# A change to a kernel

A Trainium2 kernel in raw Bass. Each change is traced through the code before it is run; then its result is given, and at the end why.

## The inputs

From the reference program:

~~~python
kernel_name = 'mk_macaron_d1_jaxref_r8_033e99'
~~~

The reference program's inputs, by name, type and shape:

~~~text
L0_attn_x: float32 [4, 1024, 128]
L0_attn_norm1_w: float32 [128]
L0_attn_in_proj_w: float32 [548, 128]
L0_attn_conv_w: float32 [288, 4]
L0_attn_conv_b: float32 [288]
L0_attn_A_log: float32 [4, 16]
L0_attn_dt_bias: float32 [4]
L0_attn_D: float32 [4]
L0_attn_out_proj_w: float32 [128, 256]
L0_attn_norm2_w: float32 [128]
L0_attn_gate_w: float32 [352, 128]
L0_attn_up_w: float32 [352, 128]
L0_attn_down_w: float32 [128, 352]
L0_ffn_sw1: float32 [128, 256]
L0_ffn_sw2: float32 [128, 256]
L0_ffn_sw3: float32 [256, 128]
L0_ffn_ew1: float32 [8, 128, 256]
L0_ffn_ew2: float32 [8, 128, 256]
L0_ffn_ew3: float32 [8, 256, 128]
L0_ffn_rw: float32 [128, 8]
L0_ffn_rb: float32 [8]
~~~

## The kernel

This version passes the check below. Parts that the changes do not touch are left out, as marked.

~~~python
import numpy as np
import concourse.bass as bass
from concourse import mybir
from contextlib import ExitStack
F32 = mybir.dt.float32
F32R = mybir.dt.float32r
U32 = mybir.dt.uint32
I16 = mybir.dt.int16
BF16 = mybir.dt.bfloat16
ALU = mybir.AluOpType
ACT = mybir.ActivationFunctionType
P = 128
TOK = 4096
BT = 512
NB = TOK // BT
TT = BT // P
HID = 256
NE = 8
NT = 2 * TOK // P + NE
NPAIR = NT // 2
STRIDE = TOK + P
DUMMY = NE * STRIDE
ROW = P + 2
XIN = 8
YRING = 4
GROUP = 16
EARLY = 5
# ... lines 28 to 52 left out
        self.eng, self.sem, self.per, self.turn, self.k = eng, sem, per, turn, 0
# ... lines 54 to 68 left out
def macaron(nc, A, out):
    ctx = ExitStack()
    with ctx:
# ... lines 72 to 80 left out
        ident = sb("ident", [P, P])
# ... lines 82 to 94 left out
        x_tiles = part(0, [P, XIN, ROW])
        xt_more = arena[:, used[0] - XIN * ROW:used[0] - XIN * ROW + 2 * BT].rearrange("p (a b) -> p a b", a=2)
        y_out = part(0, [P, YRING, 2, P])
        hid_t = part(0, [P, 2, BT])
# ... lines 99 to 121 left out
                arena[:, 0:NB * TT * 2 * P].rearrange("p (r t c) -> p r t c", r=NB, t=TT))
        xt = sb("xt", [P, 2, BT])
        xt_at = (xt[:, 0, :], xt[:, 1, :], xt_more[:, 0, :], xt_more[:, 1, :])
        xt_hi = sb("xt_hi", [P, 2, 2 * P], F32R)
        xt_lo = sb("xt_lo", [P, 2, 2 * P], F32R)
        silu_a = sb("silu_a", [P, 2, BT])
        hid = sb("hid", [P, 2, 2, BT])
        xr = sb("xr", [P, BT])
        logits = sb("logits", [P, TT, NE])
        top = sb("top", [P, TT, 8])
        top_i = sb("top_i", [P, TT, 8], U32)
        top_f = sb("top_f", [P, TT, 2])
        gap = sb("gap", [P, TOK // P])
        gap_tanh = sb("gap_tanh", [P, TOK // P])
        share = sb("share", [P, 2, TOK // P])
        hot = sb("hot", [P, 2, 2, TT * NE])
        chosen = sb("chosen", [P, 2, TT * NE], BF16)
        base = sb("base", [P, NB + 1, NE])
        place = sb("place", [P, TT * NE])
        placed = sb("placed", [P, 2 * TT, NE])
        pos_f = sb("pos_f", [P, 2 * TT])
        pos = sb("pos", [P, NB, 2 * TT], U32)
        pad_row = sb("pad_row", [P, NE], U32)
        small = sb("small", [P, 4, NE])
        tile_e = sb("tile_e", [P, NT])
        tile_w = sb("tile_w", [P, NT], U32)
        row_f = sb("row_f", [P, NT])
        row_at = sb("row_at", [P, NT], U32)
        dest = sb("dest", [P, NT], U32)
        ps_a = ps("ps_a", [P, 2, BT])
        ps_b = ps("ps_b", [P, 2, BT])
        ps_go = ps("ps_go", [P, 2, BT])
        ps_tr = ps("ps_tr", [P, 2, BT])
# ... lines 155 to 160 stand in the diff
        pow_in = sb("pow_in", [P, 3])
        w_tap = sb("w_tap", [P, TAPS, DI])
        w_bc = sb("w_bc", [P, 2 * DS])
        w_z = sb("w_z", [P, DI])
        w_dt = sb("w_dt", [P, P])[:, :]
        w_out = sb("w_out", [P, 2, P])
        w_gate = sb("w_gate", [P, FF])
        w_up = sb("w_up", [P, FF])
        w_down = sb("w_down", [P, FC, P])
        restart = sb("restart", [P, CB, CH], BF16)
        restart_small = sb("restart_small", [P, TT, CT])
        causal = sb("causal", [P, CT, NH, CH], BF16)
        own_head = sb("own_head", [P, DI])
        halo_zero = sb("halo_zero", [P, TAPS - 1])
        zt = part(1, [P, TAPS - 1 + BT])
        zn = part(1, [P, TT, P])
        us = sb("us", [P, 2, 2, BT])[:, :, :, :]
        zs = sb("zs", [P, 2, 2, BT])[:, :, :, :]
        t_all = part(1, [P, 6, BT])
        t_more = hid.rearrange("p a b c -> p (a b) c")
        t0, t1, t2, t3 = ((t_all[:, n, :], t_more[:, n, :]) for n in range(4))
        t4 = (t_all[:, 4, :], silu_a[:, 0, :])
        t5 = t_all[:, 5, :]
        t6 = (xt[:, 0, :], xt[:, 1, :])
        t7 = sb("t7", [P, BT])[:, :]
        hn = silu_a[:, 1, :].rearrange("p (t d) -> p t d", t=TT)
        taps_in = us.rearrange("p a b c -> p (a b c)")[:, 0:TAPS * (DI + 2 * DS)].rearrange("p (k c) -> p k c", k=TAPS)
        columns_in = zs.rearrange("p a b c -> p (a b c)")[:, 0:IN_COLS]
        cfs = part(1, [P, 2, BT])
        bf = sb("bf", [P, TT, CT * P])[:, :, :]
        cfx = sb("cfx", [P, TT, CT * NH * CH])[:, :, :]
        decay = sb("decay", [P, 2, TT, CT * CT + CT + 2])
# ... lines 193 to 226 left out
        banks = [pair[:, k, :] for pair in (ps_a, ps_b, ps_go, ps_tr) for k in range(2)]
# ... lines 228 to 244 left out
        scattered = sem("scattered")
        tile_in = [sem(f"tile_in{i}") for i in range(XIN)]
        y_stored = [sem(f"y_stored{i}") for i in range(YRING)]
# ... lines 248 to 261 left out
        logits_read = sem("logits_read")
# ... lines 263 to 268 left out
        rank_read = sem("rank_read")
# ... lines 270 to 280 left out
        hi_ready = sem("hi_ready")
        lo_ready = sem("lo_ready")
# ... lines 283 to 289 left out
        answer_ready = sem("answer_ready")
# ... lines 291 to 317 left out
        def after(eng, semaphore, value):
            if not (isinstance(value, int) and value <= 0):
                eng.wait_ge(semaphore, value)
# ... lines 321 to 323 left out
        def early(block):
            return block if block and SQ * block[0] + block[1] < EARLY else None
# ... lines 326 to 336 left out
        def _(sp):
# ... lines 338 to 369 left out
            for call in range(2):
# ... lines 371 to 377 left out
                sp.wait_ge(scattered, 16 * 2 * TOK // P * (call + 1))
                sp.wait_ge(b_ps_ready, 2 * NB * (call + 1))
                for i in range(NT):
                    if i and i % GROUP == 0:
                        at += list(table(mybir.EngineType.SP, row_at, i, min(GROUP, NT - i), DUMMY))
                    if i >= XIN:
                        sp.wait_ge(t_ps_ready, call * NPAIR + (i - XIN) // 2 + 1)
                        sp.wait_ge(dest_ready, call * NPAIR + (i - XIN) // 2 + 1)
                    sp.dma_start(x_tiles[:, i % XIN, :], xs[bass.ds(at[i], P), :]).then_inc(tile_in[i % XIN], 16)
                for r in range(YRING):
                    sp.wait_ge(y_stored[r], 32 * (NPAIR // YRING) * (call + 1))
# ... lines 389 to 551 left out
                do(dt_sum, at(-2))
                do(bc_spread, at(-3))
                do(route_scatter, early(at(-9)), 3)
                do(gated_output, at(-4), 0)
            in_order(body)
        def pool_route_const(pool):
            pool.iota(iota[:, :], pattern=[[0, TT], [1, NE]], base=0, channel_multiplier=0,
                      allow_small_or_imprecise_dtypes=True).then_inc(route_const, 1)
            pool.iota(rows[:, :, P + 1], pattern=[[2 * P, TOK // P]], base=0, channel_multiplier=2,
                      allow_small_or_imprecise_dtypes=True).then_inc(route_const, 1)
            pool.iota(region[:, :], pattern=[[STRIDE, NE]], base=0, channel_multiplier=0,
                      allow_small_or_imprecise_dtypes=True).then_inc(route_const, 1)
            pool.iota(base[:, 0, :], pattern=[[STRIDE, NE]], base=0, channel_multiplier=0,
                      allow_small_or_imprecise_dtypes=True).then_inc(route_const, 1)
            pool.iota(tile_iota[:, :], pattern=[[1, NT]], base=0, channel_multiplier=0,
                      allow_small_or_imprecise_dtypes=True).then_inc(route_const, 1)
            pool.iota(tile_row[:, :], pattern=[[P, NT]], base=0, channel_multiplier=0,
                      allow_small_or_imprecise_dtypes=True).then_inc(route_const, 1)
            pool.memset(fill[:, 0:P], 0.0).then_inc(route_const, 1)
            pool.memset(fill[:, P:P + 1], -1.0).then_inc(route_const, 1)
            pool.memset(fill[:, P + 1:P + 2], float(4 * TOK)).then_inc(route_const, 1)
            pool.memset(ones[:, :], 1.0).then_inc(rank_const, 1)
            pool.memset(earlier[:, :], 1.0).then_inc(rank_const, 1)
            pool.wait_ge(rank_const, 2)
            pool.affine_select(out=earlier[:, :], in_=earlier[:, :], compare_op=ALU.is_gt, fill=0.0, base=0,
                               pattern=[[1, P]], channel_multiplier=-1).then_inc(rank_const, 1)
        def pool_rstd(pool, own, turn, blocks=1):
            at = slice(turn % NB, turn % NB + blocks)
            pool.wait_ge(mv_ready, turn + blocks)
            own.step(pool.tensor_scalar(var_eps[:, at, :], mv[:, at, :, 1], LN_EPS, None, ALU.add))
            own.settle()
            pool.tensor_tensor(rstd[:, at, :], var_eps[:, at, :], minus_half[:, 0:blocks, :], ALU.pow).then_inc(rstd_ready, blocks)
        def pool_scatter(pool, turn, which=range(2 * TT)):
# ... lines 585 to 590 stand in the diff
            pool.wait_ge(combined, NB)
            pool.iota(rows[:, :, P + 1], pattern=[[2 * P, TOK // P]], base=0, channel_multiplier=2,
                      allow_small_or_imprecise_dtypes=True).then_inc(tokens_again, 1)
        def pool_answers(pool, call, p):
            pair = call * NPAIR + p
            pool.wait_ge(dest_ready, pair + 1)
            pool.wait_ge(answer_ready, pair + 1)
            for j in range(2):
                i = 2 * p + j
                pool.indirect_dma_start(ys, bass.IndirectOffsetOnAxis(dest[:, i:i + 1], 0),
                                        y_out[:, p % YRING, j, :], None, bounds_check=2 * TOK - 1,
                                        oob_is_err=False).then_inc(y_stored[p % YRING], 16)
        def pool_ffn(pool, own, call):
            if call == 0:
                pool_rstd(pool, own, 0)
                pool_route_const(pool)
                pool_rstd(pool, own, 1)
                for n in range(NB):
                    pool_scatter(pool, n)
                    if n == 0:
                        pool_rstd(pool, own, 2, 2)
                    if n == 1:
                        pool_rstd(pool, own, 4, 4)
                pool_clear_features(pool)
                pool_mixer_const(pool)
            else:
                for n in range(EARLY, NB):
                    pool_rstd(pool, own, NB + n)
                for n in range(EARLY, NB):
                    pool_scatter(pool, NB + n)
            for p in range(NPAIR):
                pool_answers(pool, call, p)
        @block.gpsimd
        def _(pool):
            own = Own(pool, own_pool)
            pool.memset(ident[:, :], 0.0).then_inc(ident_ready, 1)
            pool.memset(minus_half[:, :, :], -0.5).then_inc(ident_ready, 1)
            pool.wait_ge(ident_ready, 2)
            pool.affine_select(out=ident[:, :], in_=ident[:, :], compare_op=ALU.not_equal, fill=1.0, base=0,
# ... lines 630 to 633 left out
        def act_mixer_const(act):
            act.wait_ge(conv_in, 32)
            act.activation(w_dt.rearrange("p (h c) -> p h c", h=NH),
                           columns_in[:, IN_COLS - NH:].rearrange("p (h a) -> p h a", a=1).broadcast_to([P, NH, 2 * DS]),
                           ACT.Copy).then_inc(mixer_const_act, 1)
            act.activation(w_bc[:, :], columns_in[:, 2 * DI:2 * DI + 2 * DS], ACT.Copy).then_inc(mixer_const_act, 1)
        def act_mixer(act):
# ... lines 641 to 663 left out
            def zt_copy(b, q):
# ... lines 665 to 673 left out
                halo_own.step(act.activation(zt[:, 0:TAPS - 1], halo, ACT.Copy))
                halo_own.settle()
                halo_own.step(act.activation(zt[:, TAPS - 1:], pb["zt"], ACT.Copy, scale=col[:, C_NORM1:C_NORM1 + 1]))
# ... lines 677 to 687 left out
            def bc_copy(b, q):
# ... lines 689 to 691 left out
                act.activation(bc_raw[:, :], pb["bc"][:, 0:TAPS - 1 + P], ACT.Copy).then_inc(bc_raw_ready, 1)
# ... lines 693 to 709 left out
            def theta(b, q):
# ... lines 711 to 713 left out
                act.activation(t2[q], t1[q], ACT.Copy, scale=root_a[:, :])
# ... lines 715 to 735 left out
            def arctan(b, q):
# ... lines 737 to 739 left out
                act.activation(t2[q], t2[q], ACT.Copy, scale=float(1 / np.pi)).then_inc(turns_ready, 1)
# ... lines 741 to 748 left out
            def tm_copy(b, q, k):
# ... lines 750 to 753 left out
                act.activation(tm[:, k % 2, :], pb["tm"][k][:, 0:DI + P], ACT.Copy).then_inc(tm_ready, 1)
            def hnt_copy(b, q):
# ... lines 756 to 758 left out
                act.activation(hnt, pb["hnt"], ACT.Copy, scale=col[:, C_NORM2:C_NORM2 + 1]).then_inc(hnt_ready, 1)
# ... lines 760 to 765 left out
            def c_places(b, q):
# ... lines 767 to 770 left out
                for h in range(NH):
                    rows_of = slice(h * CH, (h + 1) * CH)
                    act.activation(cfx[rows_of].rearrange("p t (j h c) -> p t j h c", j=CT, h=NH)[:, :, :, h, :],
                                   t6[q][rows_of].rearrange("p (t j c) -> p t j c", t=TT, j=CT), ACT.Copy).then_inc(cfx_ready, 1)
# ... lines 775 to 800 left out
                do(dt_parts, at(-4))
                do(softplus_exp, at(-4))
                do(tm_copy, at(-6), 2)
                do(softplus_ln, at(-4))
                do(z_norm, at(-3))
                do(tm_copy, at(-6), 3)
                do(bc_copy, at(-4))
            in_order(body)
        def act_w_hi(act, e):
            act.wait_ge(experts_in[e // 4], 32)
            act.activation(up_hi[:, e, :], w_raw[:, e, :], ACT.Copy).then_inc(w_hi_ready, 1)
        def act_route_xt(act, n, answers):
            act.wait_ge(rx_ps_ready, n + 1)
            if n:
                act.wait_ge(logits_ps_ready, NB + n)
            act.activation(xr[:, :], answers, ACT.Copy).then_inc(rx_ready, 1)
        def act_xt(act, turn):
            act.wait_ge(xt_ps_ready, turn + 1)
            if turn >= 4:
                act.wait_ge(b_ps_ready, 2 * (turn - 3))
            act.activation(xt_at[turn % 4], ps_t, ACT.Copy).then_inc(xt_ready, 1)
        def act_silu(act, turn, k):
            step = 2 * turn + k
            act.wait_ge(a_ps_ready, step + 1)
            if step >= 2:
                act.wait_ge(hid_done, step - 1)
            act.activation(silu_a[:, k, :], ps_a[:, k, :], ACT.Silu).then_inc(silu_done, 1)
        def act_tanh(act, call):
            act.wait_ge(gap_ready, NB * (call + 1))
            act.activation(gap_tanh[:, :], gap[:, :], ACT.Tanh, scale=0.5).then_inc(tanh_ready, 1)
        def act_split(act, call, p):
            pair = call * NPAIR + p
# ... lines 833 to 839 stand in the diff
            if pair >= 2:
                act.wait_ge(hid_e_done, pair - 1)
            act.activation(silu_a[:, p % 2, :].rearrange("p (j h) -> p j h", j=2), ps_pair[p % 2][:, :, 0:HID],
                           ACT.Silu).then_inc(silu_e_done, 1)
        def act_hid_t(act, call, p):
            pair = call * NPAIR + p
            act.wait_ge(ht_ps_ready, pair + 1)
            if pair >= 2:
                act.wait_ge(y_ps_ready, pair - 1)
            act.activation(hid_t[:, p % 2, :], ps_d, ACT.Copy).then_inc(ht_ready, 1)
# ... lines 850 to 864 stand in the diff
            act_experts(act, 0)
        def act_ffn_again(act):
            act_xt(act, NB)
# ... lines 868 to 876 stand in the diff
        def act_experts(act, call):
            act_tanh(act, call)
            act_split(act, call, 0)
            act_split(act, call, 1)
            for p in range(-1, NPAIR):
                if p + 1 < NPAIR:
                    act_silu_e(act, call, p + 1)
                if p >= 0:
                    act_hid_t(act, call, p)
                if p + 3 < NPAIR:
                    act_split(act, call, p + 3)
        @block.scalar
        def _(act):
            act_ffn(act)
            act.wait_ge(mixer_const, MIXER_CONST)
            act_mixer(act)
            act_ffn_again(act)
        def dve_mixer_const(dve):
            dve.wait_ge(conv_in, 32)
            for k in range(TAPS):
                r = dve.tensor_tensor(w_tap[:, k, :], taps_in[:, k, 0:DI], columns_in[:, DI:2 * DI], ALU.mult)
            r.then_inc(mixer_const_dve, 1)
        def dve_mixer(dve, combine, ffn_own):
            own = Own(dve, own_dve_front)
            def step(instruction):
                own.step(instruction)
                own.settle()
            def chunks(t):
                return t.rearrange("p (c n) -> p c n", c=CB)
            def tile_chunks(t):
                return t.rearrange("p (t j c) -> p t j c", t=TT, j=CT)
            def flat(small):
# ... lines 909 to 1080 left out
            def route_rows(b, q):
                dve_norm(dve, NB + SQ * b + q)
            def route_choice(b, q):
                dve_route(dve, ffn_own, NB + SQ * b + q, pb["rl"])
            def route_places(b, q):
                dve_places(dve, ffn_own, NB + SQ * b + q, pb["rk"])
# ... lines 1087 to 1133 left out
        def dve_norm(dve, turn):
            dve.wait_ge(mv_ready, turn + 1)
            dve.wait_ge(rstd_ready, turn + 1)
            if turn == NB:
                dve.wait_ge(tokens_again, 1)
            for t in range(TT):
                at = turn % NB * TT + t
                r = dve.tensor_scalar(rows[:, at, 0:P], x[:, at, :], mv[:, turn % NB, t, 0:1], rstd[:, turn % NB, t:t + 1],
                                      ALU.subtract, ALU.mult)
            r.then_inc(rows_ready, 1)
        def dve_route(dve, own, turn, answers=ps_r):
            n = turn % NB
            dve.wait_ge(logits_ps_ready, turn + 1)
            dve.tensor_tensor(logits[:, :, :], answers[:, 0:TT * NE].rearrange("p (t e) -> p t e", t=TT),
                              rb[:, :].rearrange("p (a e) -> p a e", a=1).broadcast_to([P, TT, NE]),
                              ALU.add).then_inc(logits_read, 1)
            dve.wait_ge(logits_read, turn + 1)
            for t in range(TT):
                r = dve.max(top[:, t, :], logits[:, t, :])
            own.step(r)
            own.settle()
            for t in range(TT):
                r = dve.max_index(top_i[:, t, :], top[:, t, :], logits[:, t, :])
            own.step(r)
            dve.tensor_tensor(gap[:, block_tiles(n)], top[:, :, 0], top[:, :, 1], ALU.subtract).then_inc(gap_ready, 1)
            own.settle()
            own.step(dve.tensor_copy(top_f[:, :, :], top_i[:, :, 0:2]))
            own.step(dve.tensor_copy(rows[:, block_tiles(n), P], top_i[:, :, 0]))
            own.settle()
            shape = [P, 2, TT, NE]
            own.step(dve.tensor_tensor(hot[:, turn % 2, :, :].rearrange("p k (t e) -> p k t e", t=TT),
                                       iota[:, :].rearrange("p (a t e) -> p a t e", a=1, t=TT).broadcast_to(shape),
                                       top_f[:, :, :].rearrange("p t (k a) -> p k t a", a=1).broadcast_to(shape),
                                       ALU.is_equal))
            own.settle()
            dve.tensor_tensor(chosen[:, turn % 2, :], hot[:, turn % 2, 0, :], hot[:, turn % 2, 1, :],
                              ALU.add).then_inc(chosen_ready, 1)
        def dve_places(dve, own, turn, answers=ps_k):
            n = turn % NB
            dve.wait_ge(rank_ps_ready, turn + 1)
            own.step(dve.tensor_tensor(place[:, :].rearrange("p (t e) -> p t e", t=TT),
                                       answers[:, 0:TT * NE].rearrange("p (t e) -> p t e", t=TT),
                                       base[:, n:n + 1, :].broadcast_to([P, TT, NE]), ALU.add))
            dve.tensor_tensor(base[:, n + 1, :], base[:, n, :], answers[:, TT * NE:TT * NE + NE], ALU.add).then_inc(rank_read, 1)
            own.settle()
            own.step(dve.tensor_tensor(placed[:, :, :].rearrange("p (k t) e -> p k (t e)", k=2), hot[:, turn % 2, :, :],
                                       place[:, :].rearrange("p (a c) -> p a c", a=1).broadcast_to([P, 2, TT * NE]), ALU.mult))
            own.settle()
            own.step(dve.reduce_sum(pos_f[:, :], placed[:, :, :], axis=mybir.AxisListType.X))
            own.settle()
            dve.tensor_copy(pos[:, n, :], pos_f[:, :]).then_inc(pos_ready, 1)
        def dve_tiles(dve, own, call):
            dve.wait_ge(rank_read, NB * (call + 1))
# ... lines 1187 to 1195 left out
            own.step(dve.tensor_scalar(skip, steps, -float(P), float(STRIDE), ALU.mult, ALU.add))
            own.settle()
            shape = [P, NT, NE]
            own.step(dve.tensor_tensor(past, tile_iota[:, :].rearrange("p (t a) -> p t a", a=1).broadcast_to(shape),
                                       ends.rearrange("p (a e) -> p a e", a=1).broadcast_to(shape), ALU.is_ge))
            own.settle()
            own.step(dve.tensor_tensor(skipped, past, skip.rearrange("p (a e) -> p a e", a=1).broadcast_to(shape), ALU.mult))
            own.settle()
            own.step(dve.reduce_sum(row_f[:, :], skipped, axis=mybir.AxisListType.X))
            own.settle()
            own.step(dve.tensor_tensor(row_f[:, :], row_f[:, :], tile_row[:, :], ALU.add))
            own.settle()
            dve.tensor_scalar(row_at[:, :], row_f[:, :], float(DUMMY), None, ALU.min).then_inc(tiles_ready, 1)
            own.step(dve.reduce_sum(tile_e[:, :], past, axis=mybir.AxisListType.X))
            own.settle()
            dve.tensor_scalar(tile_w[:, :], tile_e[:, :], float(NE - 1), None, ALU.min).then_inc(which_ready, 1)
        def dve_hid(dve, turn, k):
            step = 2 * turn + k
            dve.wait_ge(silu_done, step + 1)
            dve.wait_ge(b_ps_ready, step + 1)
            if turn >= 2:
                dve.wait_ge(down_ps_ready, turn - 1)
            dve.tensor_tensor(hid[:, turn % 2, k, :], silu_a[:, k, :], ps_b[:, k, :], ALU.mult).then_inc(hid_done, 1)
        def dve_shared(dve, turn):
            n = turn % NB
            dve.wait_ge(down_ps_ready, turn + 1)
            dve.tensor_tensor(x[:, block_tiles(n), :], x[:, block_tiles(n), :],
                              ps_d.rearrange("p (t d) -> p t d", t=TT), ALU.add).then_inc(shared_added, 1)
        def dve_gates(dve, own, call):
            dve.wait_ge(tanh_ready, call + 1)
            own.step(dve.tensor_scalar(share[:, 0, :], gap_tanh[:, :], 0.25, 0.25, ALU.mult, ALU.add))
            own.step(dve.tensor_scalar(share[:, 1, :], gap_tanh[:, :], -0.25, 0.25, ALU.mult, ALU.add))
# ... lines 1228 to 1234 stand in the diff
                dve.wait_ge(tile_in[i % XIN], 16 * ((call * NT + i) // XIN + 1))
                r = dve.scalar_tensor_tensor(dest[:, i:i + 1], x_tiles[:, i % XIN, P:P + 1], tile_e[:, i:i + 1],
                                             x_tiles[:, i % XIN, P + 1:P + 2], ALU.not_equal, ALU.add)
            r.then_inc(dest_ready, 1)
        def dve_hid_e(dve, call, p):
            pair = call * NPAIR + p
            dve.wait_ge(silu_e_done, pair + 1)
            if pair >= 2:
                dve.wait_ge(ht_ps_ready, pair - 1)
            dve.tensor_tensor(hid[:, p % 2, 0, :].rearrange("p (j h) -> p j h", j=2),
                              silu_a[:, p % 2, :].rearrange("p (j h) -> p j h", j=2), ps_pair[p % 2][:, :, HID:],
                              ALU.mult).then_inc(hid_e_done, 1)
        def dve_answer(dve, call, p):
            pair = call * NPAIR + p
# ... lines 1249 to 1255 stand in the diff
                for t in range(TT):
                    at = n * TT + t
                    r = dve.scalar_tensor_tensor(x[:, at, :], y_in[call][:, n % BACK[call], t, k * P:(k + 1) * P], share[:, k, at:at + 1],
                                                 x[:, at, :], ALU.mult, ALU.add)
                if k == 0:
                    own.step(r)
                    own.settle()
            r.then_inc(combined, 1)
        def dve_ffn(dve, own):
            def arrived(n):
                dve.wait_ge(block_in[n], 16)
            arrived(0)
            dve_stats(dve, own, 0)
            dve_norm(dve, 0)
            arrived(1)
            dve_stats(dve, own, 1)
            dve.wait_ge(small_in, 32)
            dve.wait_ge(route_const, ROUTE_CONST)
            dve_route(dve, own, 0)
            dve_norm(dve, 1)
            dve_places(dve, own, 0)
            for m in (2, 3):
                arrived(m)
                dve_stats(dve, own, m)
            dve_route(dve, own, 1)
            arrived(4)
            dve_stats(dve, own, 4)
            dve_places(dve, own, 1)
            for m in range(5, NB):
# ... lines 1285 to 1304 stand in the diff
                    dve_w_lo(dve, n)
            dve_mixer_const(dve)
            dve_experts(dve, own, 0)
        def dve_ffn_again(dve, own):
            dve.wait_ge(mixer_done, NB)
            late = range(EARLY, NB)
            for n in late:
                dve_stats(dve, own, NB + n)
# ... lines 1313 to 1329 stand in the diff
            dve_gates(dve, own, call)
            dve_split(dve, call, 0)
            dve_split(dve, call, 1)
            for p in range(-1, NPAIR + 1):
                if p + 1 < NPAIR:
                    dve_hid_e(dve, call, p + 1)
                if p >= 1:
                    dve_answer(dve, call, p - 1)
                if p + 3 < NPAIR:
                    dve_split(dve, call, p + 3)
            own.settle()
        @block.vector
        def _(dve):
            own = Own(dve, own_dve)
            dve_ffn(dve, own)
            dve_mixer(dve, lambda n: dve_combine(dve, own, 0, n), own)
            dve_ffn_again(dve, own)
            for n in range(NB):
                dve_combine(dve, own, 1, n)
        def pe_mixer_const(pe):
            pe.wait_ge(mixer_const, MIXER_CONST)
            pe.wait_ge(mixer_const_dve, 1)
            pe.wait_ge(mixer_const_act, 2)
            pe.wait_ge(wm_in, 96)
        def pe_mixer(pe):
            def transposes(target, source):
                for t in range(TT):
                    r = pe.transpose(target[:, t * P:(t + 1) * P], source(t), ident[:, :])
                return r
            def projected(target, weights, taps):
                for k in range(taps):
                    shift = k if taps > 1 else TAPS - 1
# ... lines 1362 to 1397 left out
            def project_bc(b, q):
# ... lines 1399 to 1401 left out
                after(pe, rx_ready, min(n - 4, EARLY))
# ... lines 1403 to 1406 left out
            def bc_tokens(b, q):
# ... lines 1408 to 1412 left out
                pe.transpose(pb["bct"][:, 0:P], bc_silu[:, :], ident[:, :]).then_inc(bct_ps_ready, 1)
            def bc_features(b, q):
# ... lines 1415 to 1419 left out
                after(pe, rx_ready, min(n - 3, EARLY))
                transposes(pb["rep_b"], lambda t: bc_rep[:, 2 * t].rearrange("p r n -> p (r n)"))
                transposes(pb["rep_c"], lambda t: bc_rep[:, 2 * t + 1].rearrange("p r n -> p (r n)")).then_inc(rep_ps_ready, 1)
            def token_major(b, q, k):
# ... lines 1424 to 1431 left out
                if k == 3:
                    after(pe, silu_z_done[0], min(n + 2, NB))
                    after(pe, logits_read, NB + min(n - 3, EARLY))
# ... lines 1435 to 1440 left out
                for p in range(2):
                    pe.transpose(pb["tm"][k][:, p * P:(p + 1) * P], us[:, q, p, k * P:(k + 1) * P], ident[:, :])
                pe.transpose(pb["tm"][k][:, DI:DI + P], bf[:, k, (CT - 1) * P:CT * P], ident[:, :]).then_inc(tm_ps_ready, 1)
# ... lines 1444 to 1502 left out
            def out_project(b, q):
# ... lines 1504 to 1506 left out
                after(pe, rank_read, NB + min(n - 3, EARLY))
# ... lines 1508 to 1518 left out
            def gate_up(b, q, c):
# ... lines 1520 to 1527 left out
                if c == 1:
# ... lines 1529 to 1531 left out
                    after(pe, logits_read, NB + min(n - 2, EARLY))
                if c == 2:
                    after(pe, silu_g_done, FC * n + 2)
                    after(pe, rep_b_read, min(n + 3, NB))
                    after(pe, rx_ready, min(n - 1, EARLY))
# ... lines 1537 to 1556 left out
            def route_logits(b, q):
# ... lines 1558 to 1560 left out
                pe_route_logits(pe, n, pb["rl"])
            def route_rank(b, q):
# ... lines 1563 to 1565 left out
                pe_rank(pe, NB + n, pb["rk"])
# ... lines 1567 to 1602 left out
        def pe_xt(pe, turn):
            pe.wait_ge(rows_ready, turn + 1)
            after(pe, xt_ready, turn)
            for t in range(TT):
                r = pe.transpose(ps_t[:, t * P:(t + 1) * P], rows[:, turn % NB * TT + t, 0:P], ident[:, :])
            r.then_inc(xt_ps_ready, 1)
        def pe_route_xt(pe, n, answers):
            pe.wait_ge(rows_ready, NB + n + 1)
            for t in range(TT):
                r = pe.transpose(answers[:, t * P:(t + 1) * P], rows[:, n * TT + t, 0:P], ident[:, :])
            r.then_inc(rx_ps_ready, 1)
        def pe_route_logits(pe, n, answers):
            pe.wait_ge(rx_ready, n + 1)
            for t in range(TT):
                r = pe.matmul(answers[:, t * NE:(t + 1) * NE], xr[:, t * P:(t + 1) * P], rw[:, :], start=True, stop=True)
            r.then_inc(logits_ps_ready, 1)
        def pe_logits(pe, turn):
            pe.wait_ge(xt_ready, turn + 1)
            after(pe, logits_read, turn)
            for t in range(TT):
                r = pe.matmul(ps_r[:, t * NE:(t + 1) * NE], xt_at[turn % 4][:, t * P:(t + 1) * P], rw[:, :], start=True, stop=True)
            r.then_inc(logits_ps_ready, 1)
        def pe_rank(pe, turn, answers=ps_k):
            pe.wait_ge(chosen_ready, turn + 1)
            m = chosen[:, turn % 2, :]
            pe.matmul(answers[:, 0:TT * NE], earlier[:, :], m, start=True, stop=False)
            for t in range(1, TT):
                pe.matmul(answers[:, t * NE:TT * NE], ones[:, :], m[:, 0:(TT - t) * NE], start=False, stop=(t == TT - 1))
            for t in range(TT):
                r = pe.matmul(answers[:, TT * NE:TT * NE + NE], ones[:, :], m[:, t * NE:(t + 1) * NE],
                              start=(t == 0), stop=(t == TT - 1))
            r.then_inc(rank_ps_ready, 1)
        def pe_up(pe, turn, k):
            step = 2 * turn + k
            if step >= 2:
                pe.wait_ge(silu_done, step - 1)
                pe.wait_ge(hid_done, step - 1)
            pe.matmul(ps_a[:, k, :], w_shared[:, k * P:(k + 1) * P], xt_at[turn % 4], start=True,
                      stop=True).then_inc(a_ps_ready, 1)
            pe.matmul(ps_b[:, k, :], w_shared[:, HID + k * P:HID + (k + 1) * P], xt_at[turn % 4], start=True,
                      stop=True).then_inc(b_ps_ready, 1)
        def pe_down(pe, turn):
            pe.wait_ge(hid_done, 2 * turn + 2)
            after(pe, shared_added, turn)
            for t in range(TT):
                for k in range(2):
                    r = pe.matmul(ps_d[:, t * P:(t + 1) * P], hid[:, turn % 2, k, t * P:(t + 1) * P], w_shared_down[:, k, :],
                                  start=(k == 0), stop=(k == 1))
# ... lines 1651 to 1661 stand in the diff
            pe.wait_ge(lo_ready, pair + 1)
            after(pe, hid_e_done, pair - 1)
            for j in range(2):
                hi = up_hi[:, bass.ds(which[2 * p + j], 1), :].rearrange("p a h -> p (a h)")
                lo = up_lo[:, bass.ds(which[2 * p + j], 1), :].rearrange("p a h -> p (a h)")
                target = ps_pair[p % 2][:, j, :]
                mine = slice(j * P, (j + 1) * P)
                pe.matmul(target, xt_hi[:, p % 2, mine], hi, start=True, stop=False)
                pe.matmul(target, xt_hi[:, p % 2, mine], lo, start=False, stop=False)
                r = pe.matmul(target, xt_lo[:, p % 2, mine], hi, start=False, stop=True)
            r.then_inc(up_e_ps_ready, 1)
        def pe_hid_t(pe, call, p):
            pair = call * NPAIR + p
            pe.wait_ge(hid_e_done, pair + 1)
            after(pe, ht_ready, pair)
            for j in range(2):
                for k in range(2):
                    at = (2 * j + k) * P
                    r = pe.transpose(ps_d[:, at:at + P], hid[:, p % 2, 0, at:at + P], ident[:, :])
            r.then_inc(ht_ps_ready, 1)
# ... lines 1682 to 1692 stand in the diff
        def pe_ffn(pe):
            pe_xt(pe, 0)
            pe.wait_ge(small_in, 32)
            pe_logits(pe, 0)
# ... lines 1697 to 1719 stand in the diff
            pe.wait_ge(mixer_done, NB)
            pe.wait_ge(rank_read, NB + EARLY)
            pe_xt(pe, NB)
            pe_xt(pe, NB + 1)
            for n in range(NB + 1):
# ... lines 1725 to 1747 stand in the diff
            pe.wait_ge(which_ready, call + 1)
            which = list(table(mybir.EngineType.PE, tile_w, 0, GROUP, NE - 1))
            pe.wait_ge(shared_added, first + NB)
            if call == 0:
                pe.wait_ge(w_lo_ready, NE)
                pe.wait_ge(experts_down_in, 16 * NE)
            pe_tiles_t(pe, call, 0)
            pe_tiles_t(pe, call, 1)
            for p in range(-1, NPAIR + 1):
                if p + 1 < NPAIR:
                    if p >= 0 and 2 * (p + 1) % GROUP == 0:
                        which += list(table(mybir.EngineType.PE, tile_w, 2 * (p + 1), min(GROUP, NT - 2 * (p + 1)), NE - 1))
                    pe_up_e(pe, call, p + 1, which)
                if 0 <= p < NPAIR:
                    pe_hid_t(pe, call, p)
                if p >= 1:
                    pe_down_e(pe, call, p - 1, which)
                if p + 3 < NPAIR:
                    pe_tiles_t(pe, call, p + 3)
        @block.tensor
        def _(pe):
            pe.wait_ge(ident_ready, 3)
            pe_ffn(pe)
            pe_mixer_const(pe)
            pe_mixer(pe)
            pe_ffn_again(pe)
_OUT_SHAPE = (NSEQ, SEQ, P)
def kernel(**inputs):
    import concourse.bacc as bacc
    from concourse.bass_utils import run_bass_kernel_spmd as run
    arrays = laid_out(inputs)
    nc = bacc.Bacc("TRN2", target_bir_lowering=False, num_devices=1)
# ... lines 1780 to 1810 left out
~~~

## The check

Each version is built for the chip and then run in the instruction-level simulator with its race detector on. The run must end, and the outputs must be finite and agree with the reference within bounds. A version can fail by a data race, a semaphore race, a deadlock, NaN or inf, wrong values, a read of memory that it has not written, or a refusal by the build. The simulator fills memory that was never written with NaN and refuses most reads of bytes that still belong to an earlier tile.

## Change 1, to the kernel above

~~~diff
--- before.py
+++ after.py
@@ -155,6 +155,11 @@
         ps_pair = (ps_a, ps_b)
         ps_d, ps_k = ps_go[:, 0, :], ps_go[:, 1, :]
         ps_t, ps_r = ps_tr[:, 0, :], ps_tr[:, 1, :]
+        ps_turn = (ps_k, ps_t, ps_r)
+        def ps_tiles(p):
+            return ps_turn[(2 * p + 1) % 3][:, 0:2 * P]
+        def ps_answers(p):
+            return ps_turn[(2 * p + 2) % 3][:, 0:2 * P]
         col = sb("col", [P, NCOL])
         root_a = sb("root_a", [P, 1])
         root_a_inv = sb("root_a_inv", [P, 1])
@@ -585,6 +590,8 @@
             n = turn % NB
             pool.wait_ge(pos_ready, turn + 1)
             for i in which:
+                if turn >= NB and i % 2 == 0:
+                    pool.wait_ge(scattered, 16 * (turn * 2 * TT + i))
                 pool.indirect_dma_start(xs, bass.IndirectOffsetOnAxis(pos[:, n, i:i + 1], 0),
                                         rows[:, n * TT + i % TT, :], None).then_inc(scattered, 16)
         def pool_rows_again(pool):
@@ -833,7 +840,7 @@
             act.wait_ge(t_ps_ready, pair + 1)
             if pair >= 2:
                 act.wait_ge(up_e_ps_ready, pair - 1)
-            act.activation(xt_hi[:, p % 2, :], ps_tr[:, p % 2, 0:2 * P], ACT.Copy).then_inc(hi_ready, 1)
+            act.activation(xt_hi[:, p % 2, :], ps_tiles(p), ACT.Copy).then_inc(hi_ready, 1)
         def act_silu_e(act, call, p):
             pair = call * NPAIR + p
             act.wait_ge(up_e_ps_ready, pair + 1)
@@ -850,15 +857,15 @@
         def act_ffn(act):
             act_xt(act, 0)
             act_xt(act, 1)
+            act_xt(act, 2)
             act.wait_ge(shared_in, 48)
             act.activation(w_shared_down[:, :, :], w_shared_down[:, :, :], ACT.Copy, scale=0.5).then_inc(shared_down_ready, 1)
             for n in range(NB + 1):
                 if n:
                     act_silu(act, n - 1, 0)
-                if n + 2 < NB:
-                    act_xt(act, n + 2)
-                if n:
                     act_silu(act, n - 1, 1)
+                if n + 3 < NB:
+                    act_xt(act, n + 3)
                 if n < NB:
                     act_w_hi(act, n)
             act_mixer_const(act)
@@ -868,9 +875,9 @@
             act_xt(act, NB + 1)
             for n in range(NB):
                 act_silu(act, NB + n, 0)
+                act_silu(act, NB + n, 1)
                 if EARLY + n < NB:
                     act_route_xt(act, EARLY + n, ps_t)
-                act_silu(act, NB + n, 1)
                 if n + 2 < NB:
                     act_xt(act, NB + n + 2)
             act_experts(act, 1)
@@ -1228,7 +1235,7 @@
         def dve_split(dve, call, p):
             pair = call * NPAIR + p
             dve.wait_ge(hi_ready, pair + 1)
-            dve.tensor_tensor(xt_lo[:, p % 2, :], ps_tr[:, p % 2, 0:2 * P], xt_hi[:, p % 2, :].bitcast(F32),
+            dve.tensor_tensor(xt_lo[:, p % 2, :], ps_tiles(p), xt_hi[:, p % 2, :].bitcast(F32),
                               ALU.subtract).then_inc(lo_ready, 1)
             for j in range(2):
                 i = 2 * p + j
@@ -1249,7 +1256,7 @@
             dve.wait_ge(y_ps_ready, pair + 1)
             if p >= YRING:
                 dve.wait_ge(y_stored[p % YRING], 32 * (call * (NPAIR // YRING) + p // YRING))
-            dve.tensor_copy(y_out[:, p % YRING, :, :], ps_k[:, 0:2 * P].rearrange("p (j d) -> p j d", j=2)).then_inc(answer_ready, 1)
+            dve.tensor_copy(y_out[:, p % YRING, :, :], ps_answers(p).rearrange("p (j d) -> p j d", j=2)).then_inc(answer_ready, 1)
         def dve_combine(dve, own, call, n):
             dve.wait_ge(block_in[n], 16 * (call + 2))
             for k in range(2):
@@ -1285,20 +1292,21 @@
                 arrived(m)
                 dve_stats(dve, own, m)
             dve_norm(dve, 2)
+            dve_norm(dve, 3)
+            dve_route(dve, own, 2)
             dve_w_lo(dve, 0)
             for n in range(1, NB + 2):
+                if n + 1 < NB:
+                    dve_places(dve, own, n + 1)
+                if n + 3 < NB:
+                    dve_norm(dve, n + 3)
                 if n + 2 < NB:
-                    dve_norm(dve, n + 2)
-                if n + 1 < NB:
-                    dve_route(dve, own, n + 1)
+                    dve_route(dve, own, n + 2)
                 if n <= NB:
                     dve_hid(dve, n - 1, 0)
-                if n + 1 < NB:
-                    dve_places(dve, own, n + 1)
-                if n + 2 == NB:
+                    dve_hid(dve, n - 1, 1)
+                if n + 1 == NB:
                     dve_tiles(dve, own, 0)
-                if n <= NB:
-                    dve_hid(dve, n - 1, 1)
                 if n >= 2:
                     dve_shared(dve, n - 2)
                 if n < NB:
@@ -1313,17 +1321,18 @@
             for n in late:
                 dve_norm(dve, NB + n)
             for n in range(NB + 1):
+                late = EARLY + n
                 if n < NB:
                     dve_hid(dve, NB + n, 0)
-                if 1 <= n <= NB - EARLY:
-                    dve_places(dve, own, NB + EARLY + n - 1)
+                if EARLY <= late - 2 < NB:
+                    dve_places(dve, own, NB + late - 2)
+                if EARLY <= late - 1 < NB:
+                    dve_route(dve, own, NB + late - 1)
                 if n < NB:
                     dve_hid(dve, NB + n, 1)
                 if n:
                     dve_shared(dve, NB + n - 1)
-                if n < NB - EARLY:
-                    dve_route(dve, own, NB + EARLY + n)
-                if n == NB - EARLY:
+                if late - 2 == NB - 1:
                     dve_tiles(dve, own, 1)
             dve_experts(dve, own, 1)
         def dve_experts(dve, own, call):
@@ -1651,11 +1660,12 @@
             r.then_inc(down_ps_ready, 1)
         def pe_tiles_t(pe, call, p):
             pair = call * NPAIR + p
-            after(pe, lo_ready, pair - 1)
+            if p >= 5:
+                pe.wait_ge(answer_ready, pair - 4)
             for j in range(2):
                 i = 2 * p + j
                 pe.wait_ge(tile_in[i % XIN], 16 * ((call * NT + i) // XIN + 1))
-                r = pe.transpose(ps_tr[:, p % 2, j * P:(j + 1) * P], x_tiles[:, i % XIN, 0:P], ident[:, :])
+                r = pe.transpose(ps_tiles(p)[:, j * P:(j + 1) * P], x_tiles[:, i % XIN, 0:P], ident[:, :])
             r.then_inc(t_ps_ready, 1)
         def pe_up_e(pe, call, p, which):
             pair = call * NPAIR + p
@@ -1682,11 +1692,12 @@
         def pe_down_e(pe, call, p, which):
             pair = call * NPAIR + p
             pe.wait_ge(ht_ready, pair + 1)
-            after(pe, answer_ready, pair)
+            if p + 2 >= NPAIR:
+                pe.wait_ge(answer_ready, pair - 2)
             for j in range(2):
                 for k in range(2):
                     at = (2 * j + k) * P
-                    r = pe.matmul(ps_k[:, j * P:(j + 1) * P], hid_t[:, p % 2, at:at + P],
+                    r = pe.matmul(ps_answers(p)[:, j * P:(j + 1) * P], hid_t[:, p % 2, at:at + P],
                                   w_down_e[:, bass.ds(which[2 * p + j], 1), k, :].rearrange("p a d -> p (a d)"),
                                   start=(k == 0), stop=(k == 1))
             r.then_inc(y_ps_ready, 1)
@@ -1697,23 +1708,24 @@
             pe_xt(pe, 1)
             pe.wait_ge(rank_const, 3)
             pe_rank(pe, 0)
+            pe_logits(pe, 1)
+            pe_xt(pe, 2)
             for n in range(NB + 1):
                 if n + 1 < NB:
-                    pe_logits(pe, n + 1)
+                    pe.wait_ge(rank_read, n + 1)
+                    pe_rank(pe, n + 1)
+                if n + 2 < NB:
+                    pe_logits(pe, n + 2)
                 if n == 1:
                     pe.wait_ge(shared_in, 48)
                     pe.wait_ge(shared_down_ready, 1)
                 if n:
                     pe_up(pe, n - 1, 0)
-                if n + 1 < NB:
-                    pe.wait_ge(rank_read, n + 1)
-                    pe_rank(pe, n + 1)
-                if n + 2 < NB:
-                    pe_xt(pe, n + 2)
-                if n:
                     pe_up(pe, n - 1, 1)
                 if n >= 2:
                     pe_down(pe, n - 2)
+                if n + 3 < NB:
+                    pe_xt(pe, n + 3)
             pe_down(pe, NB - 1)
             pe_experts(pe, 0)
         def pe_ffn_again(pe):
@@ -1725,23 +1737,23 @@
                 late = EARLY + n
                 if n < NB:
                     pe_up(pe, NB + n, 0)
+                if EARLY <= late - 2 < NB:
+                    pe.wait_ge(rank_read, NB + late - 2)
+                    pe_rank(pe, NB + late - 2)
+                if EARLY <= late - 1 < NB:
+                    pe.wait_ge(logits_read, NB + late - 1)
+                    pe_route_logits(pe, late - 1, ps_r)
+                if n < NB:
+                    pe_up(pe, NB + n, 1)
                 if late < NB:
                     pe.wait_ge(xt_ready, NB + n + 2)
                     pe_route_xt(pe, late, ps_t)
-                if 0 <= n - 1 < NB - EARLY:
-                    pe.wait_ge(rank_read, NB + late - 1)
-                    pe_rank(pe, NB + late - 1)
-                if n < NB:
-                    pe_up(pe, NB + n, 1)
-                if late < NB:
-                    pe.wait_ge(logits_read, NB + late)
-                    pe_route_logits(pe, late, ps_r)
+                if n:
+                    pe_down(pe, NB + n - 1)
                 if n + 2 < NB:
                     if late < NB:
                         pe.wait_ge(rx_ready, late + 1)
                     pe_xt(pe, NB + n + 2)
-                if n:
-                    pe_down(pe, NB + n - 1)
             pe_experts(pe, 1)
         def pe_experts(pe, call):
             first = call * NB
~~~

### Trace

1. Hunks in order.
- `ps_turn`: three PSUM banks `ps_k`, `ps_t`, `ps_r` rotate for expert tiles and answers.
- `pool_scatter`: new waits on `scattered` for `turn >= NB`.
- `act_split`: reads `ps_tiles(p)`.
- `act_ffn`: `act_xt(2)` hoisted; the loop now does both silus, then `act_xt(n + 3)`.
- `act_ffn_again`: both silus precede `act_route_xt`.
- `dve_split`, `dve_answer`: read the rotating banks.
- `dve_ffn`: norm 3 and route 2 hoisted; loop has places n+1, norm n+3, route n+2, then both hids.
- `dve_ffn_again`: places and route one trip later.
- `pe_tiles_t`: the `lo_ready` wait is removed, `answer_ready` at `pair - 4` added for `p >= 5`.
- `pe_down_e`: the `answer_ready` wait is kept only for the last two pairs, at `pair - 2`.
- `pe_ffn`: logits 1 and xt 2 hoisted before the loop; loop has rank n+1, logits n+2, ups, down, xt n+3.
- `pe_ffn_again`: rank, logits, xt and down reordered.

2. Bank rotation. Tiles use index (2p+1)%3: p=0→1, 1→0, 2→2, 3→1, 4→0, 5→2. Answers use (2p+2)%3: p=0→2, 1→1, 2→0, 3→2. PE order is tiles 0, 1, 2, 3, down 0, tiles 4, down 1, tiles 5, down 2, tiles 6. Is each previous user drained?
- Tiles 3 in bank 1 follows tiles 0; `pe_up_e(0)` has already waited `lo_ready` ≥ 1.
- Down 0 in bank 2 follows tiles 2; `pe_up_e(2)` precedes it with `lo_ready` ≥ 3.
- Tiles 5 in bank 2 follows down 0; its wait is `answer_ready` ≥ 1.
- Middle, tiles 20 (bank 2) follows down 15 (bank 2); the wait is `answer_ready` ≥ 16 in call 0, which covers answer 15.
The removed waits are replaced there.

3. The end of the rotation, NPAIR=36. Tiles 35 is bank 2 and follows down 30, with `answer_ready` ≥ 31. Down 32 (bank 0) follows tiles 34, covered by up 34's `lo_ready` ≥ 35. Down 33 (bank 2) follows tiles 35, covered by up 35. Down 34 (bank 1) follows down 31; its wait is 32. Down 35 (bank 0) follows down 32; its wait is 33. The count closes at `if p + 2 >= NPAIR`.

4. Operands: `ps_tiles(p)` is `[P, 256]` of a 512-column bank, sliced at j*P, so the two transposes stay within columns 0 to 255. ACT and DVE both read the bank, but `dve_split` waits `hi_ready` ≥ pair+1 first, so those reads do not meet. The legality of the operands is unchanged.

5. Pool: for turn 13, i=0 the wait is 16·104 on `scattered`. Each earlier turn issues 8 scatters; call 0 gives 64, and turns 8 to 12 give 40, so 104 are already issued, wherever the early route scatters them. At i=2 the wait is 106, with two more issued. It asks for nothing not yet issued. The mixer's early scatter may split `which`; that caller's arguments are partly left out.

6. Now the start of `pe_ffn`, by hand. PE program order is:
- `pe_xt(0)`, needing `rows_ready` ≥ 1.
- `pe_logits(0)`.
- `pe_xt(1)`, needing `rows_ready` ≥ 2 and `xt_ready` ≥ 1.
- `pe_rank(0)`, needing `chosen_ready` ≥ 1.
- `pe_logits(1)`, needing `xt_ready` ≥ 2 and `logits_read` ≥ 1.
- `pe_xt(2)`, with `pe.wait_ge(rows_ready, turn + 1)`, that is `rows_ready` ≥ 3.
- loop n=0: `pe.wait_ge(rank_read, 1)`, then `pe_rank(1)`.
Who gives the third `rows_ready`, and when?

7. `rows_ready` is raised once per `dve_norm`. DVE program order is stats 0, norm 0, stats 1, route 0, norm 1, places 0, stats 2 and 3, route 1, stats 4, places 1, stats 5 to 7, norm 2. The printed line before the hunk is `dve_places(dve, own, 1)`, and `dve_norm(dve, 2)` stands as unchanged context after the stats loop. So after norm 1 the semaphore is 2, and the third increment lies behind places 1.

8. Does places 1 reach its end? Its first line is `dve.wait_ge(rank_ps_ready, turn + 1)`, value 2. `rank_ps_ready` is raised once by each `pe_rank`. At this point only `pe_rank(0)` has run, so the value is 1. The second raise is `pe_rank(1)`, which stands on the PE queue behind the blocked `pe_xt(2)`.

9. Check the feeding steps so that both engines really arrive there. Route 0 waits `logits_ps_ready` ≥ 1, given by logits 0. Places 0 waits `rank_ps_ready` ≥ 1, given by rank 0. Route 1 waits `logits_ps_ready` ≥ 2, given by the hoisted logits 1, before xt 2. DVE therefore gets through route 1, raises `chosen_ready` to 2, and stops at places 1. PE stops at xt 2 with `rows_ready` at 2. The cycle is PE xt 2 → DVE norm 2 → DVE places 1 → PE rank 1 → PE xt 2.

10. Could reordering break it? A semaphore wait sits in the engine's own instruction stream. The Trainium skill's TensorE page allows only weight loads to be pulled ahead, with matmuls kept in program order; its PSUM page gives VectorE a strict FIFO queue. Neither rank 1 nor norm 2 can pass. In the old order, n=0 ran logits 1, `rank_read` ≥ 1, rank 1 and only then xt 2, so places 1 was fed. The hoist of `pe_xt(pe, 2)` removed that order without moving norm 2 ahead of places 1.

11. Could another engine help? ACT does xt 0 and 1, then `act_xt(act, 2)` waits `xt_ps_ready` ≥ 3, which needs xt 2. Pool performs scatter 0 and rstd 2–3, then scatter 1 waits `pos_ready` ≥ 2, raised by places 1. Both join the wait; neither raises `rank_ps_ready` or `rows_ready` in any printed line.

12. Remaining places, briefly. `hot` and `chosen` have two slots: route 3 at n=1 follows places 1 and places 2, and places 1 waited for rank 1, so slot 1 is free. In `pe_ffn_again`, `pe_up(NB+7, 0)` waits `silu_done` ≥ 29; silu step 28 follows `act_xt(15)` on ACT's FIFO. In the same function, late routes 5, 6, 7 occur at n=1, 2, 3 and ranks at n=2, 3, 4 on both PE and DVE; these agree.

13. Weighing: the bank rotation and the repeated-call reordering close in what was traced. The startup cycle of steps 6 to 9 depends on no timing, occurs before the first block's routing is finished, and no later hazard can be met before it. The forecast is a deadlock in call 0, with PE at `pe_xt(2)` and DVE at `dve_places(1)`.

Verdict before the run: it deadlocks (chance of passing: 3 in 100).

### Result

The version deadlocked.

~~~text
DeadlockException: Deadlock detected!
simulate(): machine quiescent with 24 timeline(s) still parked — deadlock:
  core 0 I-1592: parked on SemWait { wait: SyncWait { sync_type: semaphore, id: 150, ant_name: Some("pos_ready"), wait_mode: sem_ge_imm, wait_value: Some(2), wait_reg: None }, receive_overhead_ns: 8 }
  core 0 I-3265: parked on SemWait { wait: SyncWait { sync_type: semaphore, id: 139, ant_name: Some("xt_ps_ready"), wait_mode: sem_ge_imm, wait_value: Some(3), wait_reg: None }, receive_overhead_ns: 8 }
  core 0 I-5057: parked on SemWait { wait: SyncWait { sync_type: semaphore, id: 148, ant_name: Some("rank_ps_ready"), wait_mode: sem_ge_imm, wait_value: Some(2), wait_reg: None }, receive_overhead_ns: 7 }
[cut]
~~~

## Trying a fix

Steps 6 to 9 found it. `rank_ps_ready` at 2 is DVE's `places` 1; `xt_ps_ready` at 3 is `act_xt(act, 2)`; `pos_ready` at 2 is Pool's scatter 1. PE's wait for `rows_ready` 3 falls in the cut. Norm 2 must precede places 1, which keeps the hoisted `pe_xt(pe, 2)`.

~~~diff
--- before.py
+++ after.py
@@ -1288,9 +1288,9 @@
             arrived(4)
             dve_stats(dve, own, 4)
+            dve_norm(dve, 2)
             dve_places(dve, own, 1)
             for m in range(5, NB):
                 arrived(m)
                 dve_stats(dve, own, m)
-            dve_norm(dve, 2)
             dve_norm(dve, 3)
             dve_route(dve, own, 2)
~~~

Norm 2 needs `mv_ready` and `rstd_ready` at 3. Stats 2 and 3 precede it, and Pool runs `pool_rstd(pool, own, 2, 2)` after scatter 0, fed by places 0. Then xt 2 and rank 1 proceed. Later trips put rank n+1 before xt n+3, matching DVE. The norm takes no step of `own`, so no count shifts. The remaining risk is a hidden fault in bank rotation, the late blocks or left-out mixer lines; traced orders close, so passing is likely. Chance of passing: 82 in 100.

The patched version passed the check.

The pass confirms that norm 2 ahead of `dve_places(dve, own, 1)` opens the cycle, though the patched version was not run on a chip. It cures the fault and keeps every hoist; places 1 now stands behind norm 2 and its `rstd_ready` wait. "Norm 2 must precede places 1" holds only while xt 2 stays ahead of rank 1; issuing xt 2 after `pe_rank(pe, n + 1)` and before `pe_logits(pe, n + 2)` at n = 0 is another place to mend.

## Why change 1 failed

Waits that close a circle through in-order queues never clear. The order comes from the code's waits, with in-order matmuls and a strict FIFO VectorE queue from the skill pages. Before the change, xt 2 was issued after rank 1, and that order protected these lines. The printed messages show the parked waits of DVE, ACT and Pool; that PE stands at xt 2 is read from the code, since its wait is not among the printed lines. A chip would hang too, since the cycle depends on no timing; that is not run.

The trace in hindsight. The forecast was right, and steps 6 to 9 decided it. One clause of step 13 is false: the cycle does not occur before the first block's routing is finished, since `dve_places(dve, own, 0)` has run and step 11 itself has scatter 0 performed; it is the second block's routing that stops. The forecast does not rest on that clause.

Step 7 misplaces one line: the line just before the hunk is `for m in range(5, NB):`, and `dve_places(dve, own, 1)` stands one line above it; the order drawn from it is right. Step 7 also passes over the `dve_stats` body, which is left out; I-5057 confirms that DVE got past the stats calls before places 1. Step 5 leaves the early scatter's arguments open. The patched version's pass answers for that and for the bank rotation of steps 2 and 3 in the simulator only, since it keeps both. The trace named no second fault, and the run showed none.

To carry over. When a call is moved earlier on one engine, as ahead of a software-pipelined loop, write out each engine's program order around it and check that no increment its waits need stands, directly or through further engines, behind a wait for something issued after the moved call.
